# A change to a kernel

A Trainium2 kernel in raw Bass. Each change is traced through the code before it is run; then its result is given, and at the end why.

## The inputs

From the reference program:

~~~python
kernel_name = 'mk_adj_preln_d1_adj_256_1eaeac'
_drawn_inputs = setup_inputs
def setup_inputs(seed: int = 0):
    np.random.seed(seed)
    _w = jnp.asarray
    def _rec_inputs():
        import jax
        import jax.numpy as jnp
        _gk = jax.random.key(seed)
        x = -0.0005207 + 1.001 * jax.random.normal(jax.random.fold_in(_gk, 1), (8, 2048, 256), jnp.float32)
        _w = (1.0 + jnp.arange(2048, dtype=jnp.float32)) ** -0.5
        _w = _w / _w.mean()
        _pij = jnp.clip(0.00390625 * _w[:, None] * _w[None, :], 0.0, 1.0)
        _a = jax.random.uniform(jax.random.fold_in(_gk, 2), (8, 2048, 2048)) < _pij
        adj = _a.astype(jnp.int32)
        return x, adj
    x, adj = _rec_inputs()
    def _L0_gnn_setup():
        import jax, jax.numpy as jnp
        import numpy as np
        B, N, D = (8, 1024, 256)
        H, HO = (4, 64)
        T = 5
        NEG = -1000000000.0
        EPS = 1e-06
        key = jax.random.key(seed)
        ks = jax.random.split(key, 6)
        nodes_embed = jax.random.normal(ks[0], (B, N, D), dtype=jnp.float32)
        node_adj = jax.random.randint(ks[1], (B, N, N), 0, T + 1)
        W = jax.random.normal(ks[2], (H, D, HO), dtype=jnp.float32) * (1.0 / np.sqrt(D))
        a_src = jax.random.normal(ks[3], (H, T, HO), dtype=jnp.float32) * 0.1
        a_dst = jax.random.normal(ks[4], (H, T, HO), dtype=jnp.float32) * 0.1
        bias = jnp.zeros((H, HO), dtype=jnp.float32)
        ln_gamma = jnp.ones((H, HO), dtype=jnp.float32)
        ln_beta = jnp.zeros((H, HO), dtype=jnp.float32)
        return {'nodes_embed': nodes_embed, 'node_adj': node_adj, 'W': W, 'a_src': a_src, 'a_dst': a_dst, 'bias': bias, 'ln_gamma': ln_gamma, 'ln_beta': ln_beta}
    _L0_gnn_all = _L0_gnn_setup()
    _L0_gnn_in = {k: v for k, v in _L0_gnn_all.items() if k in ('W', 'a_src', 'a_dst', 'bias', 'ln_gamma', 'ln_beta', )}
    del _L0_gnn_all
    return {
        "x": x,
        "adj": adj,
        "L0_gnn_W": _L0_gnn_in["W"],
        "L0_gnn_a_src": _L0_gnn_in["a_src"],
        "L0_gnn_a_dst": _L0_gnn_in["a_dst"],
        "L0_gnn_bias": _L0_gnn_in["bias"],
        "L0_gnn_ln_gamma": _L0_gnn_in["ln_gamma"],
        "L0_gnn_ln_beta": _L0_gnn_in["ln_beta"],
    }
def setup_inputs(seed=0):
    import zlib
    import numpy as np
    out = dict(_drawn_inputs(seed))
    spreads = {'L0_gnn_bias': (0.0, 0.1), 'L0_gnn_ln_gamma': (1.0, 0.2), 'L0_gnn_ln_beta': (0.0, 0.1)}
    factors = {}
    for name, (base, spread) in spreads.items():
        noise = np.random.default_rng([zlib.crc32(name.encode()), seed]).standard_normal(out[name].shape)
        drawn = base * np.exp(spread * noise) if base else spread * noise
        out[name] = jnp.asarray(drawn.astype(out[name].dtype))
    for name, factor in factors.items():
        out[name] = (out[name] * factor).astype(out[name].dtype)
    return out
~~~

## The kernel

This version passes the check below. Parts that the changes do not touch are left out, as marked.

~~~python
from contextlib import ExitStack
import concourse.bass as bass
from concourse import mybir
P = 128
HEADS, HEAD_DIM, TYPES = 4, 64, 5
DIM = HEADS * HEAD_DIM
KC = DIM // P
AUG = HEAD_DIM + 1
PROJ = 2 * HEADS * TYPES
SRC, DST = 0, HEADS * TYPES
GCOLS = HEADS * 4 * AUG
UNIT_TILES = 4
UNIT = UNIT_TILES * P
# ... lines 14 to 17 left out
START = 24
def done(n):
    return n + START + 1
def freed(n, depth):
    return n + START + 1 - depth
def wait_apart(engine, semaphore, value, passed):
    engine.wait_ge(semaphore, value)
    engine.sem_inc(passed, 1)
# ... lines 26 to 31 stand in the diff
AX = mybir.AxisListType
def build(nc, x, adj, W, a_src, a_dst, bias, gamma, beta, out):
    batches, nodes, _ = x.shape
    tiles = nodes // P
    all_tiles = batches * tiles
    units = all_tiles // UNIT_TILES
    batch_units = tiles // UNIT_TILES
# ... lines 39 to 42 left out
    h_dram = nc.dram_tensor("h_rows", (batches * nodes, HEADS * AUG), F32).ap()
    uv_dram = nc.dram_tensor("uv_rows", (batches * nodes, GCOLS), F16).ap()
    score_dram = nc.dram_tensor("score_rows", (batches * nodes, PROJ), F32).ap()
    scoreT_dram = nc.dram_tensor("score_cols", (PROJ, batches * nodes), F32).ap()
    hsum_dram = nc.dram_tensor("h_sum", (batches, 2 * HEADS * AUG), F16).ap()
    keep = ExitStack()
    with keep:
        def sb(stack, name, shape, dt):
            return stack.enter_context(nc.sbuf_tensor(name, shape, dt))
        def ps(stack, name, shape, dt):
            return stack.enter_context(nc.psum_tensor(name, shape, dt))
# ... lines 54 to 59 stand in the diff
        beta_b = sb(keep, "beta_b", [P, DIM], F32)
        rho = sb(keep, "rho", [P, all_tiles, HEADS], F32)
        neg_d = sb(keep, "neg_d", [P, batches * HEADS * tiles], F32)
        eps = sb(keep, "eps", [P, 2], F32)
        extremes = sb(keep, "extremes", [P, 3, HEADS], F32)
        degree = sb(keep, "degree", [P, all_tiles + 8], F32)
        sum_aa = sb(keep, "sum_aa", [P, 2 * UNIT_TILES], F32)
        verdict = sb(keep, "verdict", [P, 1], I32)
        edge = [sb(keep, f"edge{i}", [P, tiles * P], I32) for i in (0, 1)]
        a_row = [sb(keep, f"a_row{i}", [P, tiles, P], BF16) for i in (0, 1)]
        edge_loaded = [sem(keep, f"edge_loaded{i}") for i in (0, 1)]
        cast_done, a_turned = sem(keep, "cast_done"), sem(keep, "a_turned")
        uv0 = sb(keep, "uv0", [P, tiles, HEADS, 4 * AUG], F16)
        casts = (edge, a_row, edge_loaded, cast_done, a_turned)
        with ExitStack() as early:
            wx = sb(early, "wx", [P, KC, DIM + PROJ], F32)
# ... lines 76 to 94 stand in the diff
        a_t = sb(s, "a_t", [P, HEADS // 2, PROJ], F32)
        w_t = sb(s, "w_t", [P, HEADS // 2, KC, P], F32)
        w_ps = ps(s, "w_ps", [P, HEADS // 2, KC, P], F32)
        v_ps = ps(s, "v_ps", [P, KC, 256], F32)
# ... lines 99 to 102 left out
        with nc.Block() as block:
            @block.sync
            def _(sp):
                for h in range(HEADS):
                    sp.dma_start(wx[:, :, h * HEAD_DIM:(h + 1) * HEAD_DIM],
                                 W[h].rearrange("(k p) e -> p k e", p=P)).then_inc(loaded, 16)
# ... lines 109 to 112 left out
                for first, a in ((SRC, a_src), (DST, a_dst)):
                    for h in range(HEADS):
                        row, col = (h % 2) * HEAD_DIM, first + h * TYPES
                        with nc.allow_non_contiguous_dma(reason="1280 numbers, once"):
                            sp.dma_start(a_t[row:row + HEAD_DIM, h // 2, col:col + TYPES],
                                         a[h].rearrange("t e -> e t")).then_inc(a_loaded, 16)
                for row, to in ((bias, bias_b), (gamma, gamma_b), (beta, beta_b)):
                    flat = row.rearrange("h e -> (h e)").rearrange("(o n) -> o n", o=1)
                    sp.dma_start(to[:, :], flat.to_broadcast([P, DIM])).then_inc(broadcast, 16)
                sp.wait_ge(broadcast, 48)
            @block.gpsimd
            def _(pool):
                nc.gpsimd.memset(a_t[:], 0.0).then_inc(a_clear, 1)
                nc.gpsimd.memset(eps[:, 0:1], LN_EPS)
# ... lines 127 to 132 stand in the diff
                for ident in (ident16, ident32):
                    nc.gpsimd.affine_select(out=ident[:], in_=ident[:], compare_op=ALU.not_equal,
                                            fill=1.0, base=0, pattern=[[-1, P]],
                                            channel_multiplier=1).then_inc(made, 1)
            @block.tensor
            def _(pe):
                pe.wait_ge(loaded, 16 * HEADS)
                pe.wait_ge(made, 3)
                for pair in range(HEADS // 2):
# ... lines 142 to 162 left out
def rows_block(nc, sb, ps, sem, batches, tiles, groups, x_rows, adj_rows, wx, ident32, rho, neg_d,
# ... lines 164 to 170 left out
    edge, a_row, edge_loaded, cast_done, a_turned = casts
    WHOLES = 8
    with ExitStack() as s:
# ... lines 174 to 185 left out
        hsum = sb(s, "hsum", [1, 2, HEADS * AUG], F16)
# ... lines 187 to 195 left out
        stats_done, mv_done, dev_done = sem(s, "stats_done"), sem(s, "mv_done"), sem(s, "dev_done")
# ... lines 197 to 207 left out
        sum_stored, passed = sem(s, "sum_stored"), sem(s, "passed")
# ... lines 209 to 211 left out
        def at(b):
# ... lines 213 to 230 left out
        with nc.Block() as block:
# ... lines 232 to 309 left out
            def _(act):
                def take_deviation(b):
                    act.wait_ge(mv_done, done(b))
                    act.wait_ge(rstd_done, freed(b, 1))
                    nc.scalar.activation(deviation[:], mean_var[:, :, 1], ACT.Sqrt,
                                         bias=eps[:, 0:1]).then_inc(dev_done, 1)
# ... lines 316 to 422 left out
            def _(dve):
# ... lines 424 to 466 left out
                def make_uv(b, q, t):
# ... lines 468 to 471 left out
                    dve.wait_ge(lo_done, freed(tiles * b + t, WHOLES))
# ... lines 473 to 488 left out
                def take_sum(b):
                    dve.wait_ge(sum_made, done(b))
                    dve.wait_ge(sum_stored, 16 * (b + START))
                    nc.vector.tensor_copy(heads_of(hsum[:, 0, :])[:, :, 0:HEAD_DIM],
                                          heads_of(sum_ps[0:1, 0:DIM])).then_inc(max_done, 1)
                def take_sum_lo(b):
                    dve.wait_ge(max_done, done(3 * b + 1))
                    nc.vector.tensor_tensor(heads_of(hsum[:, 1, :])[:, :, 0:HEAD_DIM],
                                            heads_of(sum_ps[0:1, 0:DIM]),
                                            heads_of(hsum[:, 0, :])[:, :, 0:HEAD_DIM],
                                            ALU.subtract).then_inc(sum_copied, 1)
                def take_batch_max(b, q):
                    dve.wait_ge(e_copied, done(tiles * b + tiles - 1))
                    dve.wait_ge(max_done, done(3 * b - 1))
                    wait_apart(dve, pair_max_done, done(pairs * b + pairs - 1), passed)
# ... lines 504 to 562 left out
def load_edge_tile(sp, adj_rows, edge, edge_loaded, m, slot):
    sp.dma_start(edge[slot][:], adj_rows[bass.ds(m * P, P), :]).then_inc(edge_loaded[slot], 16)
def cast_edge_tile(nc, act, edge, a_row, edge_loaded, degree, cast_done, m, slot):
    act.wait_ge(edge_loaded[slot], 16 * done(m // 2))
# ... lines 567 to 620 stand in the diff
                                             sem(s, "gamma_done"))
        y_based, y_done = sem(s, "y_based"), sem(s, "y_done")
        def over(t, n=HEAD_DIM):
            return t.unsqueeze(2).to_broadcast([P, UNIT_TILES, n])
        def row_of_head(row, h):
            cols = row[:, h * HEAD_DIM:(h + 1) * HEAD_DIM]
            return cols.unsqueeze(1).to_broadcast([P, UNIT_TILES, HEAD_DIM])
# ... lines 628 to 652 stand in the diff
                def add_to_y(g, i):
                    h, q = i % HEADS, i // HEADS % 2
                    pool.wait_ge(scale_done, done(g))
                    nc.gpsimd.tensor_tensor(scaled[:], scaled[:], row_of_head(gamma_b, h), ALU.mult
                                            ).then_inc(gamma_done, 1)
                    pool.wait_ge(gamma_done, done(g))
                    if h == 0:
                        pool.wait_ge(y_based, done(g // HEADS))
# ... lines 661 to 667 stand in the diff
                    if not first:
                        add_to_y(g - 1, i - 1)
                for i in range(body):
# ... lines 671 to 676 left out
            def _(sp):
                def load_scores(unit, h):
                    row = SRC + h * TYPES
                    cols = bass.ds(unit % units * UNIT, UNIT)
                    sp.dma_start(s_row[:, h, :], scoreT_dram[row:row + 1, cols].to_broadcast([P, UNIT])
                                 ).then_inc(s_loaded[h], 16)
# ... lines 683 to 691 stand in the diff
                    sp.dma_start(uv[q][:, part * UNIT_TILES:(part + 1) * UNIT_TILES, :, :].rearrange(
                        "p t h c -> p t (h c)"),
                        rows.rearrange("(t p) c -> p t c", p=P)).then_inc(uv_loaded, 16)
                def unit_rows(dram, k):
                    return dram[bass.ds(k * UNIT, UNIT), :].rearrange("(t p) d -> p t d", p=P)
                def store(k, q):
                    sp.wait_ge(y_done, done(HEADS * k + HEADS - 1))
                    sp.dma_start(unit_rows(out_rows, k), y[q][:]).then_inc(y_stored[q], 16)
                def unit(k, u, first):
                    q = u % 2
                    sp.wait_ge(m_made, done(2 * (k // batch_units * tiles) - 1))
                    wait_apart(sp, uv_loaded, 16 * (2 * (k + batch_units) + START), passed)
                    load_uv(k + batch_units, 1 - u // batch_units, u % batch_units)
                    load_sums(k + batch_units, 1 - u // batch_units, u % batch_units)
                    sp.wait_ge(h_used, freed(HEADS * k, HEADS + 1))
                    sp.dma_start(h_own[q][:], unit_rows(h_dram, k)).then_inc(own_loaded[q], 16)
                    sp.wait_ge(y_stored[q], 16 * (k // 2 + START))
# ... lines 709 to 715 stand in the diff
                                       (h + CAST_AHEAD + 1) % 2)
                        if h == 3 and not first:
# ... lines 718 to 723 stand in the diff
                for m in range(4, CAST_AHEAD + 1):
                    sp.wait_ge(cast_done, done(m - 2))
                    load_edge_tile(sp, adj_rows, edge, edge_loaded, m, m % 2)
                for u in range(2 * batch_units):
                    unit(u, u, u == 0)
                if batches > 2:
                    with sp.Fori(1, batches // 2) as i:
                        for u in range(2 * batch_units):
                            unit(2 * batch_units * i + u, u, False)
                store(units - 1, 1)
                for q in (0, 1):
                    sp.wait_ge(y_stored[q], 16 * (START + units // 2))
            @block.scalar
            def _(act):
                def cast(m, slot):
                    act.wait_ge(a_turned, freed(2 * m + 1, 4))
# ... lines 740 to 764 stand in the diff
                        act.wait_ge(s_loaded[h], 16 * done(p // HEADS))
                        act.wait_ge(unit_ready, done(p // HEADS))
                    act.wait_ge(masks_done, freed(chunks * p + c, chunks))
                    for j in range(4):
                        col = h * tiles + 4 * c + j
                        last = nc.scalar.activation(step[slot][:, j, :], s_row[:, h, :], ACT.Sign,
                                                    scale=-1.0, bias=neg_now[parity][:, col:col + 1])
                    last.then_inc(step_done, 1)
                def take_products(p, h, pair):
                    act.wait_ge(m_made, done(2 * p + pair))
                    if pair == 0:
                        act.wait_ge(folded, freed(p, 2))
                    nc.scalar.activation(seg[h % 2][:, 2 * pair:2 * pair + 2, :],
                                         m_ps[pair][:, :, 0:4 * AUG], ACT.Copy).then_inc(m_copied, 1)
                def head_deviation(g):
                    act.wait_ge(var_done, done(g))
                    nc.scalar.activation(stat[:, 2, :], stat[:, 1, :], ACT.Sqrt, bias=eps[:, 1:2],
# ... lines 782 to 804 stand in the diff
                    if m < 2:
# ... lines 806 to 816 stand in the diff
                    turn(i, i, i < 2, False)
                if passes > 2 * body:
                    with act.Fori(1, passes // body - 1) as r:
# ... lines 820 to 826 left out
            def _(pe):
                def transpose(m, i, half):
                    if half == 0:
                        pe.wait_ge(cast_done, done(m))
                    pe.wait_ge(at_done, freed(2 * m + half, 2))
                    for j in range(half_tiles):
# ... lines 833 to 869 stand in the diff
                        last.then_inc(chunk_used, 1)
# ... lines 871 to 892 stand in the diff
                                transpose(p + T_AHEAD, i + T_AHEAD, c // 2)
            @block.vector
            def _(dve):
                def prepare_unit(k, parity):
                    now = neg_d[:, bass.ds(k % units // batch_units * (HEADS * tiles), HEADS * tiles)]
                    nc.vector.tensor_copy(neg_now[parity][:], now).then_inc(unit_ready, 1)
                STEPS = 6
                def own(g, steps):
# ... lines 901 to 908 stand in the diff
                    rows = rho[:, bass.ds(g // HEADS * UNIT_TILES, UNIT_TILES), i % HEADS]
                    nc.vector.tensor_tensor(num[:], both[:, :, 0:AUG], over(rows, AUG), ALU.mult
# ... lines 911 to 918 stand in the diff
                    own(g, 3)
                    dve.wait_ge(scale_done, done(g - 2))
                    nc.vector.tensor_tensor(o[i % 2][:], num[:, :, 0:HEAD_DIM], over(rden[:]), ALU.mult
                                            ).then_inc(fin_step, 1)
                def add_bias(g, i):
                    own(g, 4)
                    nc.vector.tensor_tensor(o[i % 2][:], o[i % 2][:], row_of_head(bias_b, i % HEADS),
                                            ALU.add).then_inc(fin_step, 1)
                def relu_add_h(g, i):
                    h, parity = i % HEADS, i // HEADS % 2
                    own(g, 5)
                    if h == 0:
                        dve.wait_ge(own_loaded[parity], 16 * (2 * (g // body) + 2 + START))
                    nc.vector.scalar_tensor_tensor(
                        out=o[i % 2][:], in0=o[i % 2][:], scalar=0.0,
                        in1=h_own[parity][:, :, h * AUG:h * AUG + HEAD_DIM],
                        op0=ALU.max, op1=ALU.add).then_inc(h_used, 1)
                def head_sum(g, i):
                    dve.wait_ge(h_used, done(g))
                    nc.vector.tensor_reduce(stat[:, 0, :], o[i % 2][:], axis=AX.X, op=ALU.add
                                            ).then_inc(fin_step, 1)
                def centre(g, i):
                    own(g, 6)
                    nc.vector.scalar_tensor_tensor(out=o[i % 2][:], in0=over(stat[:, 0, :]),
                                                   scalar=1.0 / HEAD_DIM, in1=o[i % 2][:],
                                                   op0=ALU.mult, op1=ALU.subtract).then_inc(centred, 1)
                def variance(g):
                    dve.wait_ge(squared, done(g))
                    nc.vector.tensor_reduce(stat[:, 1, :], sq[:], axis=AX.X, op=ALU.add
                                            ).then_inc(var_done, 1)
                def invert_deviation(g):
                    dve.wait_ge(dev_done, done(g))
                    nc.vector.reciprocal(stat[:, 3, :], stat[:, 2, :]).then_inc(rstd_done, 1)
                def scale(g, i):
                    dve.wait_ge(rstd_done, done(g))
                    dve.wait_ge(y_done, done(g - 1))
                    nc.vector.scalar_tensor_tensor(out=scaled[:], in0=o[i % 2][:], scalar=-1.0,
                                                   in1=over(stat[:, 3, :]), op0=ALU.mult,
                                                   op1=ALU.mult).then_inc(scale_done, 1)
                def mask_free(p, c):
                    if c < chunks - 1:
                        dve.wait_ge(chunk_used, freed((chunks - 1) * p + c, 2 * (chunks - 1)))
                    else:
                        dve.wait_ge(m_made, freed(2 * p + 1, 4))
                by_dve = [c for c in range(chunks) if c not in by_act]
                def above_tile(p, i, j):
                    h, parity = i % HEADS, i // HEADS % 2
                    if j == 0:
                        dve.wait_ge(s_loaded[h], 16 * done(p // HEADS))
                    one = nc.vector.tensor_scalar(
                        above[by_dve.index(j // 4)][:, j % 4, :], s_row[:, h, :],
                        neg_now[parity][:, h * tiles + j:h * tiles + j + 1], ALL_BITS,
                        ALU.is_gt, ALU.mult)
                    if j % 4 == 3:
                        one.then_inc(above_done, 1)
                def mask_chunk(p, i, c):
                    mask_free(p, c)
                    if c in by_act:
                        slot = by_act.index(c)
                        dve.wait_ge(step_done, done(len(by_act) * p + slot))
                        bits = step[slot]
                    else:
                        slot = by_dve.index(c)
                        dve.wait_ge(above_done, done(len(by_dve) * p + slot))
                        bits = above[slot]
                    cols = slice(4 * c, 4 * c + 4)
# ... lines 985 to 995 stand in the diff
                    if h == 2:
                        prepare_unit(k + 1, 1 - parity)
                    if h == 0:
                        dve.wait_ge(at_done, done(2 * (UNIT_TILES * k + UNIT_TILES - 1) + 1))
                        nc.vector.tensor_tensor(sum_aa[:], sum_aa[:], squares[parity][:], ALU.add)
# ... lines 1001 to 1028 stand in the diff
                    divide(g, ig)
                    above_tile(p, i, 10)
                    add_bias(g, ig)
                    above_tile(p, i, 11)
# ... lines 1033 to 1042 stand in the diff
                    fold_parts(g, i)
                    variance(g - 1)
                    times_rho(g, i)
                    add_v_part(g)
# ... lines 1047 to 1049 left out
                    head_sum(g, i)
                    invert_deviation(g - 1)
                    centre(g, i)
# ... lines 1053 to 1060 stand in the diff
                    turn(i, i, i > 2)
                with dve.Fori(1, passes // body) as r:
                    for i in range(body):
# ... lines 1064 to 1069 left out
def verdict_block(nc, sb, ps, sem, all_tiles, extremes, degree, sum_aa, verdict):
    with ExitStack() as s:
        sums = sb(s, "sums", [P, 2], F32)
# ... lines 1073 to 1077 left out
        with nc.Block() as block:
            @block.vector
            def _(dve):
                nc.vector.tensor_reduce(sums[:, 0:1], degree[:, 0:all_tiles], axis=AX.X, op=ALU.add)
                nc.vector.tensor_reduce(sums[:, 1:2], sum_aa[:], axis=AX.X, op=ALU.add).then_inc(summed, 1)
# ... lines 1083 to 1087 left out
                nc.vector.scalar_tensor_tensor(
                    out=good[:, 4, :], in0=total[:, 0:1].to_broadcast([P, HEADS]),
                    scalar=EDGE_ROOT * EDGE_ROOT, in1=total[:, 1:2].to_broadcast([P, HEADS]),
                    op0=ALU.mult, op1=ALU.is_equal).then_inc(step, 1)
# ... lines 1092 to 1103 left out
def general_block(nc, sb, ps, sem, batches, tiles, all_tiles, x_rows, adj_rows, out_rows, h_dram,
                  score_dram, scoreT_dram, ident32, bias_b, gamma_b, beta_b, eps, verdict):
    span = tiles * P
    with ExitStack() as s:
# ... lines 1108 to 1128 left out
        head_done, var_done, dev_done = sem(s, "g_head_done"), sem(s, "g_var_done"), sem(s, "g_dev_done")
        y_done, y_stored, chain = sem(s, "g_y_done"), sem(s, "g_y_stored"), sem(s, "g_chain")
# ... lines 1131 to 1135 left out
        with nc.Block() as block:
            @block.sync
            def _(sp):
                wrong = sp.value_load(verdict[0:1, 0:1], min_val=0, max_val=1)
                with sp.If(wrong > 0):
                    for one in (head_done, product_done):
                        sp.sem_inc(one, 1)
                    sp.sem_inc(y_stored, 16)
                    with sp.Fori(0, all_tiles) as n:
# ... lines 1145 to 1147 left out
                        for to, row in ((edge, adj_rows), (source, score_dram), (x_own, x_rows)):
                            sp.dma_start(to[:], row[rows, :]).then_inc(own_loaded, 16)
                        sp.dma_start(by_head(h_own), h_dram[rows, :].rearrange(
                            "p (h e) -> p h e", h=HEADS)[:, :, 0:HEAD_DIM]).then_inc(own_loaded, 16)
                        for h in range(HEADS):
                            sp.wait_ge(head_done, HEADS * n + h + 1)
                            first = DST + h * TYPES
# ... lines 1155 to 1166 left out
            def _(act):
                wrong = act.value_load(verdict[0:1, 0:1], min_val=0, max_val=1)
                with act.If(wrong > 0):
                    with act.Fori(0, all_tiles) as n:
                        for h in range(HEADS):
# ... lines 1172 to 1175 left out
                            for quarter in range(tiles // 4):
                                cols = slice(4 * quarter, 4 * quarter + 4)
# ... lines 1178 to 1280 left out
~~~

## The check

Each version is built for the chip and then run in the instruction-level simulator with its race detector on. The run must end, and the outputs must be finite and agree with the reference within bounds. A version can fail by a data race, a semaphore race, a deadlock, NaN or inf, wrong values, a read of memory that it has not written, or a refusal by the build. The simulator fills memory that was never written with NaN and refuses most reads of bytes that still belong to an earlier tile. The race detector takes semaphore waits and drains, with what follows from them, as order. Queue order serves between TensorE's matmuls and transposes, except in the row-tile case below; on another engine it does not order a compute instruction's write after an earlier compute instruction's read, whatever the distance. It also counts as data races, when nothing orders them, two engines on one PSUM bank and 32-partition quadrant, reads included; two matmuls from different row tiles of one tiling mode into one bank and quadrant; and two Pool instructions in which different Q7 cores both read or both write the same 16 partitions, the cores being counted from each operand's start partition. A wait on an engine's compute instruction covers its earlier compute instructions. Most reads of SBUF or PSUM bytes last written under another tensor's name are refused, padding included.

## Change 1, to the kernel above

~~~diff
--- before.py
+++ after.py
@@ -26,6 +26,7 @@
 F32, F16, BF16, I32 = mybir.dt.float32, mybir.dt.float16, mybir.dt.bfloat16, mybir.dt.int32
 F8, I8, U8 = mybir.dt.float8e4, mybir.dt.int8, mybir.dt.uint8
 EDGE_ROOT = 8.0
+NONE_AT_ALL = 2.0 ** -60
 ALL_BITS = 255.0
 ALU = mybir.AluOpType
 ACT = mybir.ActivationFunctionType
@@ -54,6 +55,7 @@
         def sem(stack, name):
             return stack.enter_context(nc.semaphore(name))
         ident16 = sb(keep, "ident16", [P, P], BF16)
+        eps_row = sb(keep, "eps_row", [1, P], BF16)
         ident32 = sb(keep, "ident32", [P, P], F32)
         bias_b = sb(keep, "bias_b", [P, DIM], F32)
         gamma_b = sb(keep, "gamma_b", [P, DIM], F32)
@@ -76,19 +78,19 @@
             xt = [sb(early, f"xt{q}", [P, tiles, DIM], F32) for q in (0, 1)]
             stats = sb(early, "stats", [P, tiles, 6], F32)
             x_loaded = [sem(early, f"x_loaded{q}") for q in (0, 1)]
-            setup_block(nc, sb, ps, sem, W, a_src, a_dst, bias, gamma, beta, wx, ident16, ident32,
+            setup_block(nc, sb, ps, sem, W, a_src, a_dst, bias, gamma, beta, wx, ident16, eps_row, ident32,
                         bias_b, gamma_b, beta_b, eps, extremes, sum_aa, x_rows, xt, x_loaded,
                         stats)
             rows_block(nc, sb, ps, sem, batches, tiles, groups, x_rows, adj_rows, wx, ident32, rho,
                        neg_d, eps, extremes, h_dram, uv_dram, score_dram, scoreT_dram, hsum_dram,
                        xt, stats, x_loaded, degree, casts, uv0)
         edges_block(nc, sb, ps, sem, batches, tiles, units, batch_units, x_rows, adj_rows, out_rows,
-                    h_dram, uv_dram, scoreT_dram, hsum_dram, ident16, bias_b, gamma_b, beta_b,
+                    h_dram, uv_dram, scoreT_dram, hsum_dram, ident16, eps_row, bias_b, gamma_b, beta_b,
                     rho, neg_d, eps, degree, sum_aa, casts, uv0)
         verdict_block(nc, sb, ps, sem, all_tiles, extremes, degree, sum_aa, verdict)
         general_block(nc, sb, ps, sem, batches, tiles, all_tiles, x_rows, adj_rows, out_rows, h_dram,
                       score_dram, scoreT_dram, ident32, bias_b, gamma_b, beta_b, eps, verdict)
-def setup_block(nc, sb, ps, sem, W, a_src, a_dst, bias, gamma, beta, wx, ident16, ident32,
+def setup_block(nc, sb, ps, sem, W, a_src, a_dst, bias, gamma, beta, wx, ident16, eps_row, ident32,
                 bias_b, gamma_b, beta_b, eps, extremes, sum_aa, x_rows, xt, x_loaded, stats):
     tiles = xt[0].shape[1]
     with ExitStack() as s:
@@ -127,6 +129,7 @@
                 nc.gpsimd.memset(eps[:, 1:2], HEAD_EPS)
                 nc.gpsimd.memset(extremes[:], 0.0)
                 nc.gpsimd.memset(sum_aa[:], 0.0)
+                nc.gpsimd.memset(eps_row[:], NONE_AT_ALL)
                 nc.gpsimd.memset(ident16[:], 0.0)
                 nc.gpsimd.memset(ident32[:], 0.0).then_inc(made, 1)
                 pool.wait_ge(made, 1)
@@ -567,54 +570,49 @@
     nc.scalar.activation(a_row[slot][:].rearrange("p t c -> p (t c)"), edge[slot][:], ACT.Copy,
                          accum_out=degree[:, bass.ds(m, 1)]).then_inc(cast_done, 1)
 def edges_block(nc, sb, ps, sem, batches, tiles, units, batch_units, x_rows, adj_rows, out_rows,
-                h_dram, uv_dram, scoreT_dram, hsum_dram, ident16, bias_b, gamma_b, beta_b,
+                h_dram, uv_dram, scoreT_dram, hsum_dram, ident16, eps_row, bias_b, gamma_b, beta_b,
                 rho, neg_d, eps, degree, sum_aa, casts, uv0):
     all_tiles = UNIT_TILES * units
     passes = all_tiles
     chunks = tiles // 4
-    by_act = (1, 3)
-    T_AHEAD, AV_AHEAD, CAST_AHEAD = 5, 3, 6
+    by_act = (0, 1, 3)
+    T_AHEAD, CAST_AHEAD = 5, 6
     half_tiles = tiles // 2
     body = 2 * UNIT_TILES
     edge, a_row, edge_loaded, cast_done, a_turned = casts
     with ExitStack() as s:
         at = [sb(s, f"at{i}", [P, tiles, UNIT], U8) for i in (0, 1)]
         mask = [sb(s, f"mask{i}", [P, tiles, UNIT], U8) for i in (0, 1)]
+        other = [sb(s, f"other{i}", [P, tiles, UNIT], U8) for i in (0, 1)]
         step = [sb(s, f"step{i}", [P, 4, UNIT], I8) for i in range(len(by_act))]
         above = [sb(s, f"above{i}", [P, 4, UNIT], U8) for i in range(chunks - len(by_act))]
         uv = [uv0, sb(s, "uv1", [P, tiles, HEADS, 4 * AUG], F16)]
-        hsum = sb(s, "hsum_b", [P, 2 * 2 * HEADS * AUG], F16)
+        hsum = sb(s, "hsum_b", [1, 2, HEADS, 2, 2, AUG], F16)
         s_row = sb(s, "s_row", [P, HEADS, UNIT], F32)
         h_own = [sb(s, f"h_own{i}", [P, UNIT_TILES, HEADS * AUG], F32) for i in (0, 1)]
         y = [sb(s, f"y{i}", [P, UNIT_TILES, DIM], F32) for i in (0, 1)]
         seg = [sb(s, f"seg{i}", [P, UNIT_TILES, 4 * AUG], F32) for i in (0, 1)]
-        av = [sb(s, f"av{i}", [P, UNIT_TILES, HEADS, AUG], F32) for i in (0, 1)]
         both = sb(s, "both", [P, UNIT_TILES, 2 * AUG], F32)
         num = sb(s, "num", [P, UNIT_TILES, AUG], F32)
-        v_part = sb(s, "v_part", [P, UNIT_TILES, AUG], F32)
         rden = sb(s, "rden", [P, UNIT_TILES], F32)
         o = [sb(s, f"o{i}", [P, UNIT_TILES, HEAD_DIM], F32) for i in (0, 1)]
         sq = sb(s, "sq", [P, UNIT_TILES, HEAD_DIM], F32)
         stat = sb(s, "stat", [P, 4, UNIT_TILES], F32)
         squares = [sb(s, f"squares{i}", [P, 2 * UNIT_TILES], F32) for i in (0, 1)]
         neg_now = [sb(s, f"neg_now{i}", [P, HEADS * tiles], F32) for i in (0, 1)]
-        neg_degree = [sb(s, f"neg_degree{i}", [P, 1], F32) for i in (0, 1)]
-        lone = [sb(s, f"lone{i}", [P, P], BF16) for i in (0, 1)]
         scaled = sb(s, "scaled", [P, UNIT_TILES, HEAD_DIM], F32)
         m_ps = [ps(s, f"m_ps{i}", [P, 2, 512], F32) for i in (0, 1)]
         a_ps = [ps(s, f"a_ps{i}", [P, half_tiles, P], BF16) for i in (0, 1)]
-        av_ps = [ps(s, f"av_ps{i}", [P, 512], F32) for i in (0, 1)]
         own_loaded = [sem(s, f"own_loaded{i}") for i in (0, 1)]
         s_loaded = [sem(s, f"s_loaded{h}") for h in range(HEADS)]
         y_stored = [sem(s, f"y_stored{i}") for i in (0, 1)]
         uv_loaded, passed, pe_passed = sem(s, "uv_loaded"), sem(s, "passed"), sem(s, "pe_passed")
-        at_done, unit_ready, degree_done = (sem(s, "at_done"), sem(s, "unit_ready"),
-                                            sem(s, "degree_done"))
-        lone_done, av_made, av_copied = sem(s, "lone_done"), sem(s, "av_made"), sem(s, "av_copied")
+        at_done, unit_ready = sem(s, "at_done"), sem(s, "unit_ready")
         step_done, masks_done = sem(s, "step_done"), sem(s, "masks_done")
+        others_done, sums_clear = sem(s, "others_done"), sem(s, "sums_clear")
         above_done = sem(s, "above_done")
         m_made, chunk_used, m_copied = sem(s, "m_made"), sem(s, "chunk_used"), sem(s, "m_copied")
-        fin_step, folded, av_used = sem(s, "fin_step"), sem(s, "folded"), sem(s, "av_used")
+        fin_step, folded = sem(s, "fin_step"), sem(s, "folded")
         h_used, centred, squared = sem(s, "h_used"), sem(s, "centred"), sem(s, "squared")
         var_done, dev_done = sem(s, "var_done"), sem(s, "dev_done")
         rstd_done, scale_done, gamma_done = (sem(s, "rstd_done"), sem(s, "scale_done"),
@@ -628,25 +626,18 @@
         with nc.Block() as block:
             @block.gpsimd
             def _(pool):
-                for one in (at_done, unit_ready, degree_done, lone_done, av_made,
-                            av_copied, step_done, above_done, masks_done, m_made, chunk_used, m_copied, folded,
-                            av_used, h_used, centred, squared, var_done, dev_done, y_based, y_done,
+                for one in (at_done, unit_ready, step_done, above_done, masks_done, others_done, m_made,
+                            chunk_used, m_copied, folded, h_used, centred, squared, var_done, dev_done, y_based, y_done,
                             rstd_done, scale_done, gamma_done):
                     pool.sem_inc(one, START)
                 for one in (*own_loaded, *s_loaded, *y_stored, uv_loaded):
                     pool.sem_inc(one, 16 * START)
+                nc.gpsimd.memset(hsum[:], 0.0).then_inc(sums_clear, 1)
                 def add_beta(k, q):
                     pool.wait_ge(own_loaded[q], 16 * (2 * (k // 2) + 2 + START))
                     nc.gpsimd.tensor_tensor(y[q][:], y[q][:],
                                             beta_b[:].unsqueeze(1).to_broadcast([P, UNIT_TILES, DIM]),
                                             ALU.add).then_inc(y_based, 1)
-                def take_v_part(g, i):
-                    h, q = i % HEADS, i // HEADS % 2
-                    if h == 0:
-                        pool.wait_ge(av_copied, done(g + UNIT_TILES - 1))
-                    pool.wait_ge(folded, done(g))
-                    nc.gpsimd.tensor_tensor(v_part[:], av[q][:, :, h, :], both[:, :, AUG:2 * AUG],
-                                            ALU.subtract).then_inc(av_used, 1)
                 def square(g, i):
                     pool.wait_ge(centred, done(g))
                     nc.gpsimd.tensor_tensor(sq[:], o[i % 2][:], o[i % 2][:], ALU.mult).then_inc(squared, 1)
@@ -661,7 +652,6 @@
                     cols = y[q][:, :, h * HEAD_DIM:(h + 1) * HEAD_DIM]
                     nc.gpsimd.tensor_tensor(cols, cols, scaled[:], ALU.add).then_inc(y_done, 1)
                 def turn(g, i, first):
-                    take_v_part(g, i)
                     if i % HEADS == 0:
                         add_beta(g // HEADS, i // HEADS % 2)
                     square(g, i)
@@ -683,9 +673,9 @@
                 def load_sums(g, q, part):
                     width = 2 * HEADS * AUG // batch_units
                     row = hsum_dram[bass.ds(g // batch_units % batches, 1), part * width:(part + 1) * width]
-                    first = (q * batch_units + part) * width
-                    sp.dma_start(hsum[:, first:first + width], row.to_broadcast([P, width])
-                                 ).then_inc(uv_loaded, 16)
+                    two = 2 * (part % 2)
+                    sp.dma_start(hsum[:, q, two:two + 2, 1, part // 2, :],
+                                 row.rearrange("o (h e) -> o h e", e=AUG)).then_inc(uv_loaded, 16)
                 def load_uv(g, q, part):
                     at = (g - batch_units) % (units - batch_units) + batch_units
                     rows = uv_dram[bass.ds(at * UNIT, UNIT), :]
@@ -709,7 +699,7 @@
                     sp.dma_start(y[q][:], unit_rows(x_rows, k)).then_inc(own_loaded[q], 16)
                     for h in range(HEADS):
                         p = HEADS * k + h
-                        wait_apart(sp, masks_done, done(chunks * p - 1), passed)
+                        wait_apart(sp, others_done, done(chunks * p - 1), passed)
                         load_scores(k + (h + 3) // HEADS, (h + 3) % HEADS)
                         sp.wait_ge(cast_done, done(p + CAST_AHEAD - 1))
                         load_edge_tile(sp, adj_rows, edge, edge_loaded, (p + CAST_AHEAD + 1) % all_tiles,
@@ -718,6 +708,7 @@
                             store(k - 1, 1 - q)
                 for h in range(3):
                     load_scores(0, h)
+                sp.wait_ge(sums_clear, 1)
                 for part in range(batch_units):
                     load_sums(0, 0, part)
                     sp.sem_inc(uv_loaded, 16)
@@ -740,25 +731,13 @@
                     cast_edge_tile(nc, act, edge, a_row, edge_loaded, degree, cast_done, m, slot)
                 def take_at(m, parity, it, half):
                     if it == 0 and half == 0:
-                        act.wait_ge(masks_done, freed(chunks * m, chunks * HEADS + 1))
+                        act.wait_ge(others_done, freed(chunks * m, chunks * HEADS + 1))
                     act.wait_ge(a_turned, done(2 * m + half))
                     nc.scalar.activation(
                         at[parity][:, half_tiles * half:half_tiles * (half + 1), it * P:(it + 1) * P],
                         a_ps[half][:], ACT.Square, scale=EDGE_ROOT,
                         accum_out=squares[parity][:, 2 * it + half:2 * it + half + 1]
                     ).then_inc(at_done, 1)
-                def mark_lone(n, slot):
-                    act.wait_ge(degree_done, done(n))
-                    act.wait_ge(av_made, freed(n, 2))
-                    nc.scalar.activation(lone[slot][:], ident16[:], ACT.Relu, bias=neg_degree[slot][:]
-                                         ).then_inc(lone_done, 1)
-                def take_av(n, parity, it):
-                    if it == 0:
-                        act.wait_ge(av_used, freed(n, HEADS + 1))
-                    act.wait_ge(av_made, done(n))
-                    nc.scalar.activation(av[parity][:, it, :, :].rearrange("p h e -> p (h e)"),
-                                         av_ps[it % 2][:, 0:HEADS * AUG], ACT.Copy
-                                         ).then_inc(av_copied, 1)
                 def compare(p, parity, h, c):
                     slot = by_act.index(c)
                     if slot == 0:
@@ -782,23 +761,21 @@
                                          scale=1.0 / HEAD_DIM).then_inc(dev_done, 1)
                 def turn(p, i, first, last):
                     h = i % HEADS
-                    m, n = i + T_AHEAD, i + AV_AHEAD
+                    m = i + T_AHEAD
                     ahead = (p + 1, (i + 1) // HEADS % 2, (i + 1) % HEADS)
                     if not last:
                         compare(*ahead, by_act[0])
                     cast(p + CAST_AHEAD, (i + CAST_AHEAD) % 2)
                     take_products(p, h, 0)
-                    take_av(p + AV_AHEAD, n // UNIT_TILES % 2, n % UNIT_TILES)
-                    mark_lone(p + AV_AHEAD + 1, (n + 1) % 2)
+                    if not last:
+                        compare(*ahead, by_act[1])
                     if not first:
                         head_deviation(p - 2)
+                    take_at(p + T_AHEAD, m // UNIT_TILES % 2, m % UNIT_TILES, 0)
                     if not last:
-                        compare(*ahead, by_act[1])
-                    take_at(p + T_AHEAD, m // UNIT_TILES % 2, m % UNIT_TILES, 0)
+                        compare(*ahead, by_act[2])
                     take_products(p, h, 1)
                     take_at(p + T_AHEAD, m // UNIT_TILES % 2, m % UNIT_TILES, 1)
-                for n in (0, 1):
-                    mark_lone(n, n)
                 for m in range(UNIT_TILES):
                     for half in (0, 1):
                         take_at(m, 0, m, half)
@@ -806,11 +783,8 @@
                         cast(m + 2, m % 2)
                 for c in by_act:
                     compare(0, 0, 0, c)
-                for n in range(AV_AHEAD):
-                    take_av(n, 0, n)
-                    if n + 2 <= AV_AHEAD:
-                        mark_lone(n + 2, n % 2)
-                        cast(n + 4, n % 2)
+                for m in (4, 5):
+                    cast(m, m % 2)
                 for half in (0, 1):
                     take_at(4, 1, 0, half)
                 for i in range(body):
@@ -833,37 +807,24 @@
                         last = nc.tensor.transpose(a_ps[half][:, j, :],
                                                    a_row[i % 2][:, half_tiles * half + j, :], ident16[:])
                     last.then_inc(a_turned, 1)
-                def multiply_a(n, i, q, c):
-                    parity, it = i // UNIT_TILES % 2, i % UNIT_TILES
-                    out = av_ps[it % 2][:, 0:HEADS * AUG]
-                    if c == 0:
-                        pe.wait_ge(av_copied, freed(n, 2))
-                        wait_apart(pe, at_done, done(2 * n + 1), pe_passed)
-                    for j in range(4 * c, 4 * c + 4):
-                        for part in (0, 1):
-                            v = slice((2 * part + 1) * AUG, (2 * part + 2) * AUG)
-                            nc.tensor.matmul(out, at[parity][:, j, it * P:(it + 1) * P].bitcast(F8),
-                                             uv[q][:, j, :, v], start=j == 0 and part == 0,
-                                             stop=False)
-                    if c == chunks - 1:
-                        pe.wait_ge(lone_done, done(n))
-                        for part in (0, 1):
-                            first = (2 * q + part) * HEADS * AUG
-                            last = nc.tensor.matmul(out, lone[it % 2][:], hsum[:, first:first + HEADS * AUG],
-                                                    start=False, stop=part == 1)
-                        last.then_inc(av_made, 1)
                 def multiply_m(p, i, pair, q, c):
                     h = i % HEADS
                     if c == 0:
                         wait_apart(pe, m_copied, freed(2 * p + pair, 2), pe_passed)
                     if pair == 0:
-                        wait_apart(pe, masks_done, done(chunks * p + c), pe_passed)
+                        wait_apart(pe, others_done, done(chunks * p + c), pe_passed)
                     for it in (2 * pair, 2 * pair + 1):
+                        sums = m_ps[pair][:, it % 2, 0:4 * AUG].rearrange("p (k l) -> p k l", k=2)
+                        if c == 0:
+                            nc.tensor.matmul(m_ps[pair][:, it % 2, 0:4 * AUG], eps_row[:],
+                                             hsum[:, q, h, :, :, :].rearrange("o k l e -> o (k l e)"),
+                                             start=True, stop=False)
                         for j in range(4 * c, 4 * c + 4):
-                            last = nc.tensor.matmul(m_ps[pair][:, it % 2, 0:4 * AUG],
-                                                    mask[i % 2][:, j, it * P:(it + 1) * P].bitcast(F8),
-                                                    uv[q][:, j, h, :], start=j == 0,
-                                                    stop=j == tiles - 1)
+                            tables = uv[q][:, j, h, :].rearrange("p (l k e) -> p k l e", l=2, k=2)
+                            for n, one in ((0, mask), (1, other)):
+                                last = nc.tensor.matmul(
+                                    sums[:, n, :], one[i % 2][:, j, it * P:(it + 1) * P].bitcast(F8),
+                                    tables[:, n, :, :], start=False, stop=j == tiles - 1 and n == 1)
                     if c == chunks - 1:
                         last.then_inc(m_made, 1)
                     elif pair == 1:
@@ -871,22 +832,16 @@
                 for m in range(UNIT_TILES):
                     for half in (0, 1):
                         transpose(m, m, half)
-                pe.wait_ge(uv_loaded, 16 * (2 * batch_units + START))
-                for n in range(AV_AHEAD):
-                    for c in range(chunks):
-                        multiply_a(n, n, 0, c)
                 for half in (0, 1):
                     transpose(UNIT_TILES, UNIT_TILES, half)
                 with pe.Fori(0, batches // 2) as r:
                     for i in range(2 * tiles):
                         p = 2 * tiles * r + i
                         q = i // tiles
-                        q_ahead = (i + AV_AHEAD) // tiles % 2
-                        if (i + AV_AHEAD) % tiles == 0:
-                            pe.wait_ge(uv_loaded, 16 * (2 * batch_units * (2 * r + q + 2) + START))
+                        if i % tiles == 0:
+                            pe.wait_ge(uv_loaded, 16 * (2 * batch_units * (2 * r + q + 1) + START))
                         for c in range(chunks):
                             multiply_m(p, i, 0, q, c)
-                            multiply_a(p + AV_AHEAD, i + AV_AHEAD, q_ahead, c)
                         for c in range(chunks):
                             multiply_m(p, i, 1, q, c)
                             if c % 2 == 0:
@@ -901,8 +856,9 @@
                     dve.wait_ge(fin_step, STEPS * g + steps)
                 def fold_parts(g, i):
                     dve.wait_ge(m_copied, done(2 * g + 1))
-                    nc.vector.tensor_tensor(both[:], seg[i % 2][:, :, 0:2 * AUG],
-                                            seg[i % 2][:, :, 2 * AUG:4 * AUG], ALU.add
+                    halves = seg[i % 2][:].rearrange("p t (k l e) -> p t k l e", k=2, l=2)
+                    nc.vector.tensor_tensor(both[:].rearrange("p t (k e) -> p t k e", k=2),
+                                            halves[:, :, :, 0, :], halves[:, :, :, 1, :], ALU.add
                                             ).then_inc(folded, 1)
                 def times_rho(g, i):
                     dve.wait_ge(folded, done(g))
@@ -911,8 +867,8 @@
                                             ).then_inc(fin_step, 1)
                 def add_v_part(g):
                     own(g, 1)
-                    dve.wait_ge(av_used, done(g))
-                    nc.vector.tensor_tensor(num[:], num[:], v_part[:], ALU.add).then_inc(fin_step, 1)
+                    nc.vector.tensor_tensor(num[:], num[:], both[:, :, AUG:2 * AUG], ALU.add
+                                            ).then_inc(fin_step, 1)
                 def divide(g, i):
                     own(g, 2)
                     nc.vector.reciprocal(rden[:], num[:, :, HEAD_DIM]).then_inc(fin_step, 1)
@@ -985,11 +941,13 @@
                     nc.vector.tensor_tensor(mask[i % 2][:, cols, :].bitcast(I32), bits[:].bitcast(I32),
                                             at[i // HEADS % 2][:, cols, :].bitcast(I32),
                                             ALU.bitwise_and).then_inc(masks_done, 1)
-                def negate_degree(n, slot):
-                    dve.wait_ge(cast_done, done(n))
-                    dve.wait_ge(lone_done, freed(n, 2))
-                    nc.vector.tensor_scalar(neg_degree[slot][:], degree[:, bass.ds(n, 1)], -1.0, None,
-                                            ALU.mult).then_inc(degree_done, 1)
+                def other_chunk(p, i, c):
+                    cols = slice(4 * c, 4 * c + 4)
+                    dve.wait_ge(masks_done, done(chunks * p + c))
+                    nc.vector.tensor_tensor(other[i % 2][:, cols, :].bitcast(I32),
+                                            at[i // HEADS % 2][:, cols, :].bitcast(I32),
+                                            mask[i % 2][:, cols, :].bitcast(I32),
+                                            ALU.bitwise_xor).then_inc(others_done, 1)
                 def begin(p, i):
                     h, parity = i % HEADS, i // HEADS % 2
                     k = p // HEADS
@@ -1001,28 +959,22 @@
                 def first_turn(p):
                     begin(p, p)
                     for c in range(chunks):
-                        if c in by_act:
-                            mask_chunk(p, p, c)
-                            n = 2 + len(by_act) * p + by_act.index(c)
-                            negate_degree(n, n % 2)
-                        else:
+                        if c in by_dve:
                             for j in range(4 * c, 4 * c + 4):
                                 above_tile(p, p, j)
-                            mask_chunk(p, p, c)
+                        mask_chunk(p, p, c)
+                        other_chunk(p, p, c)
                 def turn(p, i, older):
                     g, ig = p - 2, i - 2
                     begin(p, i)
-                    negate_degree(p + AV_AHEAD + 1, (i + AV_AHEAD + 1) % 2)
-                    above_tile(p, i, 0)
-                    above_tile(p, i, 1)
-                    above_tile(p, i, 2)
-                    above_tile(p, i, 3)
+                    mask_chunk(p, i, 0)
                     fold_parts(g, ig)
-                    mask_chunk(p, i, 0)
+                    other_chunk(p, i, 0)
+                    mask_chunk(p, i, 1)
                     if older:
                         variance(g - 1)
                     times_rho(g, ig)
-                    mask_chunk(p, i, 1)
+                    other_chunk(p, i, 1)
                     add_v_part(g)
                     above_tile(p, i, 8)
                     above_tile(p, i, 9)
@@ -1033,10 +985,12 @@
                     relu_add_h(g, ig)
                     mask_chunk(p, i, 2)
                     head_sum(g, ig)
+                    mask_chunk(p, i, 3)
+                    other_chunk(p, i, 2)
                     if older:
                         invert_deviation(g - 1)
-                    mask_chunk(p, i, 3)
                     centre(g, ig)
+                    other_chunk(p, i, 3)
                     if older:
                         scale(g - 1, ig - 1)
                 def last_turn(g, i):
@@ -1053,8 +1007,6 @@
                     scale(g - 1, i - 1)
                 prepare_unit(0, 0)
                 dve.wait_ge(unit_ready, done(0))
-                for n in (0, 1):
-                    negate_degree(n, n % 2)
                 for p in (0, 1):
                     first_turn(p)
                 for i in range(2, body):
~~~

### Trace

1. Hunks in order.
   - A constant `NONE_AT_ALL = 2**-60` and a kept `eps_row` [1, P] BF16, passed down and memset by Pool in setup.
   - `by_act` becomes (0, 1, 3), so `step` has 3 buffers and `above` 1.
   - `other` (two 8 KiB buffers) is new. `hsum` becomes [1, 2, HEADS, 2, 2, AUG].
   - `av`, `v_part`, `lone`, `neg_degree`, `av_ps` and their semaphores go. `others_done` and `sums_clear` are new.
   - Pool clears `hsum` and loses `take_v_part`.
   - SP rewrites `load_sums`, and waits on `others_done` and `sums_clear`.
   - ACT loses `mark_lone` and `take_av`, and gains a third `compare`.
   - PE loses `multiply_a`. `multiply_m` starts with a K=1 matmul, then multiplies `mask` and `other`, and its `uv_loaded` wait moves.
   - DVE changes `fold_parts` and `add_v_part`, adds `other_chunk`, and reorders the turn.

2. Arithmetic. `at` is 64·a² as a byte, so an edge is 0x40, and `mask` is `bits & at`. `other = at ^ mask` is the unmasked edges; XOR is exact in raw-bit mode. The old sum was rho·U(mask) + V(at) − V(mask); the new one is rho·U(mask) + V(other), which is equal. An isolated row gets 2^-60 times the sum row in numerator and denominator, so the ratio is the mean. Elsewhere the term is negligible. If column 64 of the sum row is a count near 2048, the denominator is about 2^-49 and its reciprocal is finite. That column's fill is left out, but the old path divided by it too.

3. Layout. A `uv` row per head is (l k e): the old V slices were `(2 * part + 1) * AUG`, so k is the inner index. `tables[:, n]` is [P, 2, 65] with step 130. `sums[:, n, :]` is 130 columns, so PSUM holds (k l e). `fold_parts` splits (k l e) and adds l=0 to l=1, giving `both` = (U, V). `load_sums`: width = 520/4 = 130, two heads. Parts 0 to 3 give (l, heads) = (0, 0-1), (0, 2-3), (1, 0-1), (1, 2-3), just as `part // 2` and `two` write. The k=0 half stays zero from the memset, so the layouts agree.

4. PSUM bits. The K=1 matmul has `start=True` over all 260 columns of its bank. It clears the bank, writes every column, and the 32 later matmuls use `start=False`. The Trainium skill's PSUM page says a matmul without `first_mm` adds where the bit is set, so both 130-column halves accumulate. `stop` never falls on the n=0 half, but the same page says `last_mm` has no observable effect. Could K=1 against K=128 count as different row tiles? Both start at partition 0 and the full-height matmul uses that row group too; the modes differ, while the rule names tiles of one mode. A small doubt remains.

5. First reads. `eps_row` is memset before the memset that increments `made`; PE waits `made` ≥ 3, which covers it. `hsum` is cleared with `sums_clear`, SP waits for that before the first `load_sums`, and PE waits `uv_loaded` ≥ 16·(8·1 + 24) at i = 0. Both halves of `hsum` are cleared, so no unwritten byte is read.

6. Does DVE still wait for `s_row`? `above_tile` waits for `s_loaded` only `if j == 0`, and now only j = 8..11 run. But `mask_chunk(p, i, 0)` comes earlier in both `first_turn` and `turn`. It waits `step_done` ≥ done(3p), and that `compare` waited on `s_loaded[h]` and `unit_ready` at slot 0. The order passes through ACT, also for `neg_now`.

7. Reuse of `mask`, `other`, `at`, `above`. `mask_free` for c < 3 waits on `chunk_used` of pass p−2, and c = 3 on its `m_made`. The incrementing `last` is now the `other` matmul, so both buffers are free. `other_chunk` waits `masks_done`, after `mask_free` in the same stream. `take_at` for m = 4k waits done(4m−17) = chunk 3 of pass m−5, the last reader of that parity. `above[0]` is rewritten after `other_chunk(p−1, 2)` waited for `masks_done` of its reader.

8. DVE scratch. `add_v_part` reads `both`; `divide` waits `own(g, 2)`, so the next `fold_parts` is ordered after it. `fin_step` still counts six. `sq` is rewritten after `centred(g)`, which follows `variance(g-1)`.

9. Deadlock, middle turn p. ACT in turn p−1 issues compare(p, 0), `take_products(p-1, 0)`, compare(p, 1), `head_deviation(p-3)`, `take_at(p+4, half 0)`, compare(p, chunk 3). DVE in turn p needs compare 0, then compare 1, then runs `variance(p-3)`, which frees `head_deviation(p-3)`; mask 3 comes later and needs the last compare. That `take_at` needs at most `others_done` of pass p−1 and PE's transpose in pass p−1. `invert_deviation(p-3)` follows. No cycle. In the prologue, casts 4 and 5 wait for transposes of tiles 2 and 3, both issued. Pass 0 needs only compares already issued.

10. `uv_loaded`. PE for batch B waits 16·(8(B+1)+24), now after batch B−1's last matmul, so SP may be loading batch B+1 while PE waits. Can a later increment meet it early? At unit 4B SP itself waits 16·(2(4B+4)+24), the same value, before it issues more. So no. The overwritten slot is that of batch B−1, and SP waits `m_made` ≥ done(32B−1).

11. The tail. The old PE wait at r=3, i=29 reached 16·(72+24), covering unit 31's two loads. The new last wait is for 16·(64+24). SP's own last wait covers 70 of 72, so the last `uv` and `hsum` loads are not waited for in printed lines. Who touches those bytes later? `uv0` is not reused. `hsum` lies far above the small tensors of `verdict_block`, and `general_block`'s work is behind `If(wrong > 0)`. `load_scores` for unit 32 at passes 125 to 127 likewise has no printed consumer. Whether the block's exit settles DMAs is not printed, so the doubt stays open, without a printed conflicting access.

12. Operands and space. The F8 stationary with F16 moving and a 3-D moving AP onto a 2-D output were already used; BF16 `lone` with F16 `hsum` was too. `fold_parts` has three free dims. Named tensors live in this block come to about 202,400 bytes against about 208 KiB (212,992), leaving some 10 KiB. PSUM shrinks.

13. Weighing. No printed line leads to a certain failure. The riskiest new access is DVE's read of `s_row` without its own wait, closed by `dve.wait_ge(step_done, done(len(by_act) * p + slot))`. Remaining doubts are the unwaited last loads (a semaphore or data race) and the K=1 matmul. The forecast is a pass.

Verdict before the run: it passes the check (chance of passing: 70 in 100).

### Result

The version failed with a semaphore race.

~~~text
SemaphoreRace: The program ends on core 0 but no engine of the core is ordered after these semaphore increments. Wait for each on core 0 before the program ends (a plain Pool drain also waits for Pool's own DMAs):
  semaphore $153 uv_loaded: SP (I-5949) (incremented it to 1536)
~~~

## Trying a fix

Step 11 found it: the 1536 on `uv_loaded` is 16·(72+24), unit 31's second load. Without `multiply_a`, PE's last wait stops at 16·88 and SP's at 16·94. SP issues these loads, so one closing SP wait for the full total covers both.

~~~diff
--- before.py
+++ after.py
@@ -723,4 +723,5 @@
                             unit(2 * batch_units * i + u, u, False)
                 store(units - 1, 1)
+                sp.wait_ge(uv_loaded, 16 * (2 * (units + batch_units) + START))
                 for q in (0, 1):
                     sp.wait_ge(y_stored[q], 16 * (START + units // 2))
~~~

With 32 units and 4 per batch, the new wait asks for 16·(2·36+24) = 1536, exactly what all loads supply, so it completes and orders both last loads before the program ends. It follows every SP increment and takes no space. The message names no other semaphore, and the last `load_scores` calls are unchanged. The remaining risk is a fault checked only after this one, such as wrong values. Chance of passing: 84 in 100.

The patched version passed the check.

The run confirms that a closing SP wait for the full count was enough; the patched version was not run on a chip. The patch cures the fault for the check and gives up no part of the change. A wait at the end of PE's loop would be another place. The forecast's "exactly what all loads supply" is loose: 68 loads supply 1088, the prologue's four `sp.sem_inc(uv_loaded, 16)` add 64 and `START` adds 384.

## Why change 1 failed

The check's message gives the deciding rule: before the program ends, some engine must be ordered after each DMA's semaphore increment, whether or not a reader needs the data. The removed `multiply_a` ran three passes ahead, so PE waited once more, for the tables loaded beyond the last batch, which only `multiply_a` still read. At r = 3, i = 29 that wait covered unit 31's loads, and it protected the old kernel.

A chip is probably unharmed (not run), since the last loads have no consumer in the printed code.

On a chip. Only the checker objects to this; by the code and the pages no harm to the result on a chip follows (not run).

The trace in hindsight. Step 11 reached the place and the right numbers, then looked for a later access to the same bytes, found none and left the doubt open. It weighed the unwaited increments only by whether they led to a data conflict. Step 13 named a semaphore race among its doubts, but its "No printed line leads to a certain failure" was false for the check: no printed wait in that version asked for the total.

The old PE wait quoted in step 11 belonged to the removed block. Comparing it with the sum of the increments would have shown that the change dropped the one printed wait for that sum.

Step 11's parallel doubt over `load_scores` for unit 32 had no second fault behind it under this check: the patched version passed with those lines unchanged. The doubt over the K=1 matmul likewise brought no failure.

To carry over. When a change removes a consumer that ran ahead or shifts its wait, add up every increment of the semaphore and compare the total with the largest value still waited for; under this check some engine must still be ordered after the increments of DMA loads with no reader, and, as the message puts it, a wait for each gives that order, or, for Pool's own DMAs, a plain Pool drain.
